# A change to a kernel

A Trainium2 kernel in Tile. Each change is traced through the code before it is run; then its result is given, and at the end why.

## The inputs

The reference program's inputs, by name, type and shape:

~~~text
x: float32 [4, 256, 64, 64]
L0_conv_smooth_w: float32 [256, 256, 3, 3]
L0_conv_smooth_b: float32 [256]
L0_conv_gn1_w: float32 [256]
L0_conv_gn1_b: float32 [256]
L0_conv_g_w: float32 [128, 256]
L0_conv_g_b: float32 [128]
L0_conv_theta_w: float32 [128, 256]
L0_conv_theta_b: float32 [128]
L0_conv_phi_w: float32 [128, 256]
L0_conv_phi_b: float32 [128]
L0_conv_w_w: float32 [256, 128]
L0_conv_w_b: float32 [256]
L0_conv_gn2_w: float32 [256]
L0_conv_gn2_b: float32 [256]
L1_conv_g_norm: float32 [1, 256, 1, 1]
L1_conv_w_qkv: float32 [384, 256]
L1_conv_w_out: float32 [256, 128]
L1_conv_b_out: float32 [256]
L1_conv_g_out: float32 [1, 256, 1, 1]
L2_conv_Wd1: float32 [8, 256]
L2_conv_bd1: float32 [8]
L2_conv_Wd2: float32 [2304, 8]
L2_conv_bd2: float32 [2304]
L2_conv_Wp1: float32 [8, 256]
L2_conv_bp1: float32 [8]
L2_conv_Wp2: float32 [65536, 8]
L2_conv_bp2: float32 [65536]
L2_conv_bias: float32 [256]
L3_conv_experts: float32 [4, 256, 256, 1, 1]
L3_conv_w1: float32 [64, 256]
L3_conv_w2: float32 [4, 64]
~~~

## The kernel

This version passes the check below. Parts that the changes do not touch are left out, as marked.

~~~python
from contextlib import ExitStack
import concourse.bass as bass
import concourse.tile as tile
from concourse import mybir
from concourse.masks import make_identity
from concourse._compat import with_exitstack
F32 = mybir.dt.float32
AF = mybir.ActivationFunctionType
ALU = mybir.AluOpType
AX = mybir.AxisListType
P = 128
NH = 2
HW = 64
N = HW * HW
CH = 1024
# ... lines 16 to 24 left out
TY, MY, TX, MX = 6, 4, 6, 4
IY, IX = HW // MY, HW // MX
TX1, MX1 = 4, 2
IX1 = HW // MX1
RW = MX * (IX + 1)
HP, HT = 32, 3
NC3 = -(-N // 512 // HT)
class Chain:
    def __init__(self, layers, rate=1.0, held=()):
        self.layers, self.rate, self.due = layers(self), rate, []
        self.held, self.unsettled = held, []
    def fill(self, n):
        for _ in range(min(n, len(self.held))):
            self.unsettled.append(self.held.pop(0)())
    def settle(self):
        for f in self.unsettled:
            f()
        self.unsettled = []
    def later(self, n, f):
        self.due.append((n, f))
    def pending(self):
        while self.due:
            yield 1
    def tick(self):
        due = [(k - 1, f) for k, f in self.due]
        self.due = [d for d in due if d[0] > 0]
        for k, f in due:
            if k <= 0:
                f()
    def steps(self):
# ... lines 55 to 60 stand in the diff
                    yield
                    self.tick()
@with_exitstack
def conv_preact_fast(ctx: ExitStack, tc: tile.TileContext, guard, x, wc, wtpg, ww, wqkv, wout, w1cat, wd2,
                     bd2, wp2, bp2, experts, rw1, rw2, vec, btp, bg, bo, b1cat, out):
    nc = tc.nc
    B = x.shape[0]
    cp = ctx.enter_context(tc.tile_pool(name="const", bufs=1))
    wk = ctx.enter_context(tc.tile_pool(name="work", bufs=1))
# ... lines 70 to 88 left out
    def add_by_dma(o, i):
        nc.gpsimd.dma_start(out=o, in_=i, accum_op=ALU.add)
    xp = cp.tile([P, NH, HW + 2, HW], F32, name="xp")
    big_all = cp.tile([P, NH, (HW + 2) * RW], F32, name="big")
    big = big_all[:, :, 0:N]
    tpg = cp.tile([P, 3, N], F32, name="tpg")
    ra = cp.tile([P, NH, IY, RW], F32, name="ra")
    rt = cp.tile([P, NH, IY, RW], F32, name="rt")
# ... lines 97 to 99 left out
    qT = x_cols[:, 0, :]
# ... lines 101 to 153 left out
    same = cp.tile([HT * HP, 2 * R], F32, name="same")
# ... lines 155 to 178 left out
    rows_d = tc.dram_tile([TY, P, NH, 3, NH * P], F32, name="rows_d")
    filters = tc.dram_tile([TY, P, TX - 2, NH, NH * P], F32, name="filters")
# ... lines 181 to 185 left out
    rc = big.rearrange("p h (i n) -> p h i n", n=MY * HW)[:, :, :, 2 * HW:3 * HW + 2]
# ... lines 187 to 206 left out
    def keep(rows):
        for a in rows:
            nc.sync.dma_start(out=rows_d[a], in_=u1[:, a].rearrange("p h (j o) -> p h j o", j=3))
    def filter_across(a):
# ... lines 211 to 213 left out
        if a == 2:
            t = k4("both_u").rearrange("p (b h o) -> p b h o", b=2, h=NH)
            both = [t[:, b] for b in range(2)]
        else:
            both = [k2("both_u").rearrange("p (h o) -> p h o", h=NH) if a == 4 else filter_tile("both_u") for _ in range(2)]
        nc.scalar.mul(mid, ends[:, :, 1], 0.5)
        tt(s, ends[:, :, 0], ends[:, :, 2], ALU.add)
        stt(both[0], s, 0.5, mid, ALU.mult, ALU.add)
        stt(both[1], s, 0.5, mid, ALU.mult, ALU.subtract)
        def of(k):
            return both[k - 1] if k in (1, 2) else ends[:, :, 0 if k == 0 else 2]
        return lambda k, oh, h: of(k)[:, h, bass.ts(oh, P)]
    def filters_across(w):
        n = NH * 3 * NH * P
        def load(a):
            t = big[:, a % 2, 0:n].rearrange("p (h j o) -> p h j o", h=NH, j=3)
            nc.sync.dma_start(out=t, in_=rows_d[a])
# ... lines 231 to 233 left out
        for a in range(TY):
            t = loaded[a]
            f = big[:, a % 2, n:n + (TX - 2) * NH * NH * P].rearrange("p (k h o) -> p k h o", k=TX - 2, h=NH)
            first, mid, last = (t[:, :, j, :] for j in range(3))
            for op, *args in ((tt, f[:, 0], first, last, ALU.add), (tt, f[:, 1], f[:, 0], mid, ALU.subtract),
                              (tt, f[:, 0], f[:, 0], mid, ALU.add), (stt, f[:, 2], last, 4.0, first, ALU.mult, ALU.add),
# ... lines 240 to 243 left out
            if a + 2 < TY:
                loaded.append(load(a + 2))
            nc.sync.dma_start(out=filters[a], in_=f)
    def stats_tile():
        return sp.tile([P, NH, 8, 6], F32, name="st")
# ... lines 249 to 252 left out
        return mv
    def group_finish(st, avg, eps, shift=None, between=()):
        mv, late = st() if callable(st) else aggregated(st), None
        if isinstance(mv, tuple):
# ... lines 257 to 263 stand in the diff
            var = late()
        else:
            var = mv[:, :, 1]
        gm = sp.tile([P, NH], F32, name="gm")
        nc.vector.tensor_copy(gm, pm[:, 0:NH])
        ev = sp.tile([P, NH], F32, name="ev")
        tt(ev, mv[:, :, 0], gm, ALU.subtract)
        tt(ev, ev, ev, ALU.mult)
# ... lines 272 to 278 stand in the diff
        nc.vector.tensor_scalar(rstd, pv[:, 0:NH], eps, None, ALU.add)
        rsqrt(rstd, rstd)
        for f in between[1:]:
            f()
        return mv, gm, rstd
    def norm_bias(gm, rstd, shift):
        nb = sp.tile([P, NH], F32, name="nb")
        tt(nb, shift, gm, ALU.subtract)
        tt(nb, nb, rstd, ALU.mult)
        return nb
    def affine(gm, rstd, gw, gb, before, factor):
        sc = sp.tile([P, NH], F32, name="sc")
        sh = sp.tile([P, NH], F32, name="sh")
        tt(sc, rstd, gw, ALU.mult)
        tt(sh, before, gm, ALU.subtract)
        tt(sh, sh, sc, ALU.mult)
        tt(sh, sh, gb, ALU.add)
        if factor != 1.0:
            nc.vector.tensor_scalar(sc, sc, factor, None, ALU.mult)
            nc.vector.tensor_scalar(sh, sh, factor, None, ALU.mult)
        return sc, sh
    def negated(gm, rstd):
        nb = sp.tile([P, NH], F32, name="nb")
        stt(nb, gm, -1.0, rstd, ALU.mult, ALU.mult)
        return nb
    xs_d = tc.dram_tile([B, NH, P, N], F32, name="xs_d")
    wy_d = tc.dram_tile([B, NH, P, N], F32, name="wy_d")
    image = big.rearrange("p h (i k x) -> p h i k x", k=MY, x=HW)
    planar = big_all.rearrange("p h (y x) -> p h y x", x=RW)
    PIXEL = (50, 0, 17, 34, 51, 1)
    outs = x_cols.rearrange("p h (j k n) -> p h k j n", j=MX, k=MY)
    rt_outs = rt.rearrange("p h y x -> p h (y x)")[:, :, 0:N // MY].rearrange("p h (j n) -> p h j n", j=MX)
    def inside(t):
        return t[:, :, :, 1:HW + 1]
    def down(a, image, A, T, prior=None):
        mul, add, sub = ALU.mult, ALU.add, ALU.subtract
        def rows_of(k, h):
            return image[:, h, k:k + MY * (IY - 1) + 1:MY, :]
# ... lines 317 to 327 left out
    def down_plain(a, to, prior=None):
        return down(a, xp, inside(to), rt[:, :, :, 0:HW], None if prior is None else inside(prior))
    def across_plain(k, rows):
# ... lines 331 to 333 left out
        first, second, op = ((0, 2, ALU.subtract), (1, 2, ALU.add), (2, 1, ALU.subtract), (1, 3, ALU.subtract))[k]
        tt(v.rearrange("p (h y x) -> p h y x", h=NH, x=IX1), col(first), col(second), op)
        return v
    ACROSS1 = (1, 2, 0, 3)
    PAIRS = ((1, 2), (3, 4), (0, 5))
    def across(pair):
        v = k4("v").rearrange("p (k n) -> p k n", k=2)
        mul, add, sub = ALU.mult, ALU.add, ALU.subtract
        rows = ra.rearrange("p h y x -> p (h y) x")
        def col(j):
            return rows[:, :, PIXEL[j]:PIXEL[j] + IX]
        def cols(j):
            return rows[:, :, PIXEL[j]:PIXEL[j] + 2 * (IX + 1)].rearrange("p r (k i) -> p k r i", k=2)[:, :, :, 0:IX]
        vt = v.rearrange("p k (r i) -> p k r i", i=IX)
        one, two = v[:, 0], v[:, 1]
        def each(j, f, *other):
            return [(stt, vt[:, i], col(j + i), f, other[i], mul, add) for i in range(2)]
        ops = {0: lambda: each(2, -5.0, col(4), col(5)) + each(0, 4.0, vt[:, 0], vt[:, 1]),
               1: lambda: each(1, -4.0, col(3), col(4)) + [(tt, one, one, two, add), (stt, two, two, 2.0, one, mul, sub)],
               3: lambda: [(tt, vt, cols(3), cols(1), sub), (stt, one, one, 2.0, two, mul, add),
                           (stt, two, two, 2.0, one, mul, sub)]}
# ... lines 355 to 361 stand in the diff
        if a == 2:
            return [(tt, y1, y1, t, ALU.subtract), (stt, y2, t, 2.0, y1, ALU.mult, ALU.add), (tt, y0, y0, y2, ALU.add)]
        if a == 4:
            return [(tt, y3, y3, t, ALU.subtract), (stt, t, t, 2.0, y3, ALU.mult, ALU.add), (tt, y0, y0, t, ALU.add),
# ... lines 366 to 368 left out
    def joiner(st, factor=None):
        dst, one = [None] * NH, [None] * NH
        def stats(k):
            for oh in range(NH):
                for s in range(2):
                    nc.vector.bn_stats(st[:, oh, 2 * k + s, :], image[:, oh, bass.ts(s, IY // 2), k, :])
        def take(a, oh):
            here = a in (0, 1, 3) or a == 2 and factor is not None
            dst[oh] = image[:, oh, :, a, :] if here else k4("t").rearrange("p (y x) -> p y x", x=HW)
        def products(a, k, v, u):
            ps = [bank("ps_conv") for _ in range(NH)]
            for oh in range(NH):
                for h in range(NH):
                    nc.tensor.matmul(ps[oh], u(oh, h), v[:, bass.ts(h, 512)], start=(h == 0), stop=(h == NH - 1))
                if k == 1:
                    one[oh] = k2("one").rearrange("p (y x) -> p y x", x=IX1)
                    p = ps[oh].rearrange("p (y x) -> p y x", x=IX1)
                    if factor is None:
# ... lines 387 to 390 left out
        def joined(a, k, ps):
            for oh in range(NH):
# ... lines 393 to 396 left out
                if k == 2 and factor is not None:
# ... lines 398 to 407 left out
        def row_products(a, rows):
            banks = []
            for oh in range(NH):
                if a != 5:
                    take(a, oh)
                for s in range(2):
# ... lines 414 to 418 left out
                    if a == 5:
                        banks.append((image[:, oh, bass.ts(s, RB), 3, :], ps))
# ... lines 421 to 423 left out
        def operations(a, oh, t):
            return joining(a, [image[:, oh, :, j, :] for j in range(MY)], t)
# ... lines 426 to 429 left out
    def planar_joiner(st):
        parts = {}
        def stats(k):
            for oh in range(NH):
                for s in range(2):
                    nc.vector.bn_stats(st[:, oh, 2 * k + s, :], outs[:, oh, k, bass.ts(s, 2), :])
        def products(pair, v, u):
            banks = []
            for i in range(2):
                ps = bank("ps_conv")
                for oh in range(NH):
                    for h in range(NH):
                        nc.tensor.matmul(ps[:, bass.ts(oh, IY * IX)], u[i][:, h, bass.ts(oh, P)],
                                         v[:, i, bass.ts(h, IY * IX)], start=(h == 0), stop=(h == NH - 1))
                banks.append(ps)
            if pair != (0, 5):
                parts[pair] = k4("sums").rearrange("p (k n) -> p k n", k=2)
                nc.scalar.mul(parts[pair][:, 0], banks[0], -1 / 6 if pair == (1, 2) else 1 / 24)
            return banks
        def joined(a, pair, ps, end):
            def put(*terms):
                to = outs[:, :, a] if a < 4 else rt_outs
                for j, f, t, other in terms:
                    t, other = (None if z is None else z.rearrange("p (h n) -> p h n", h=NH) for z in (t, other))
                    o = to[:, :, j]
                    stt(o, t, f, o if other is None else other, ALU.mult, ALU.add)
            if pair == (0, 5):
                put((0, 0.25, ps[0], None), (3, 1.0, ps[1], None))
            elif not end:
                s = parts[pair]
                f = -1 / 6 if pair == (1, 2) else 1 / 24
                stt(s[:, 1], ps[1], -f, s[:, 0], ALU.mult, ALU.add)
                stt(s[:, 0], ps[1], f, s[:, 0], ALU.mult, ALU.add)
            else:
                near, far = parts[1, 2], parts[3, 4]
                put(*((j, f, far[:, j % 2], near[:, j % 2]) for j, f in enumerate((1.0, 2.0, 4.0, 8.0))))
            return [outs[:, oh, a] if a < 4 else rt_outs[:, oh] for oh in range(NH)]
        def operations(a, oh, t):
            return joining(a, [outs[:, oh, j] for j in range(MY)], t)
# ... lines 469 to 472 left out
    def input_stats():
        st = stats_tile()
# ... lines 475 to 478 left out
        return (yield from group_finish(st, avg8, 1e-5))
    def normalise_planar(gm, rstd):
        nb = negated(gm, rstd)
        for t in (planar[:, :, 0, :], planar[:, :, HW + 1, :],
                  planar.rearrange("p h y (r i) -> p (h y) r i", r=MX)[:, :, :, IX:IX + 1]):
            nc.gpsimd.memset(t, 0.0)
        for q in range(4):
            for h in range(NH):
                rows = slice(q * HW // 4, (q + 1) * HW // 4)
                src = xin[:, h, rows, :].rearrange("p y (i r) -> p y r i", r=MX)
                to = planar[:, h, rows.start + 1:rows.stop + 1, :].rearrange("p y (r i) -> p y r i", r=MX)[:, :, :, 0:IX]
                if h == 0:
                    nc.vector.tensor_scalar(to, src, gm[:, 0:1], rstd[:, 0:1], ALU.subtract, ALU.mult)
                else:
                    nc.scalar.activation(to, src, AF.Identity, bias=nb[:, h:h + 1], scale=rstd[:, h:h + 1])
            yield 1
    def normalise(gm, rstd):
        nb = negated(gm, rstd)
        for q in range(4):
            rows = bass.ts(q, HW // 4)
            nc.vector.tensor_scalar(xin[:, 0, rows, :], xin[:, 0, rows, :], gm[:, 0:1], rstd[:, 0:1],
                                    ALU.subtract, ALU.mult)
            nc.scalar.activation(xin[:, 1, rows, :], xin[:, 1, rows, :], AF.Identity,
                                 bias=nb[:, 1:2], scale=rstd[:, 1:2])
            yield 0.5
# ... lines 504 to 532 stand in the diff
        for c in (0, HW + 1):
            nc.gpsimd.memset(ra[:, :, :, c:c + 1], 0.0)
        st = stats_tile()
        products, joined, _, rows_joined, joining, stats = joiner(st, 0.5)
        PRODUCTS = [(a, k) for a in range(TY) for k in ACROSS1]
        rest = []
        def some(n):
            for _ in range(min(n, len(rest))):
                op, *args = rest.pop(0)
                op(*args)
        def multiply(a, k, v, u):
            ps = products(a, k, v, u)
            if k != 1:
                w.later(1, lambda: join(a, k, ps))
        def join(a, k, ps):
            dst = joined(a, k, ps)
            if k == 3 and a == 4:
                for oh in range(NH):
                    rest.extend(joining(a, oh, dst[oh]))
                for j in range(4):
                    w.later(1 + j, lambda: some(3))
                for j in range(3):
                    w.later(5 + j, lambda j=j: stats(j))
            elif k == 3 and a == 2:
                for oh in range(NH):
                    rest.extend(joining(a, oh, dst[oh]))
                for j in range(3):
                    w.later(1 + j, lambda: some(2))
            elif k == 3:
                some(len(rest))
                for oh in range(NH):
                    w.later(1, lambda oh=oh: rows_joined(a, oh, dst[oh]))
        def load_filters(i):
            a, k = PRODUCTS[i]
            u = load_filter(a, k, 3)
            return lambda oh, h: u[:, h, bass.ts(oh, P)]
        us = load_filters(0)
        copy_x(b)
        for i, (a, k) in enumerate(PRODUCTS):
# ... lines 572 to 575 left out
            v, u = across_plain(k, ra), us
            if i + 1 < len(PRODUCTS):
                us = load_filters(i + 1)
            w.later(1, lambda a=a, k=k, v=v, u=u: multiply(a, k, v, u))
# ... lines 580 to 586 stand in the diff
        st = stats_tile()
        products, joined, rows_joined, joining, stats = planar_joiner(st)
        PRODUCTS = [(a, pair) for a in range(TY) for pair in PAIRS]
        rest = []
        def some(n):
# ... lines 592 to 599 stand in the diff
            if pair == (3, 4):
                if a == 5:
                    some(len(rest))
                w.later(1, lambda: joined(a, pair, ps, True))
            elif pair == (1, 2):
                pass
            elif a == 4:
                for oh in range(NH):
                    rest.extend(joining(a, oh, dst[oh]))
                for j in range(4):
                    w.later(1 + j, lambda: some(3))
                for j in range(3):
                    w.later(5 + j, lambda j=j: stats(j))
            elif a == 2:
                for oh in range(NH):
                    rest.extend(joining(a, oh, dst[oh]))
                for j in range(3):
                    w.later(1 + j, lambda: some(2))
            else:
# ... lines 619 to 628 stand in the diff
                pace = 1.8 if a == 5 else 0.87
# ... lines 630 to 646 stand in the diff
                op(*args)
        def across_all(a, rows):
            return [(a, k, across_plain(k, rows), lambda oh, h, k=k: u[a](k, oh, h)) for k in ACROSS1]
        filter_down((0,))
        _, gm, rstd = yield from input_stats()
        yield from normalise(gm, rstd)
        st = stats_tile()
        products, joined, row_products, rows_joined, _, stats = joiner(st)
# ... lines 655 to 670 left out
        last = [(a, k, products(a, k, v, f)) for a, k, v, f in across_all(2, ra)]
        for row, rows in ((3, rc), (4, rb)):
# ... lines 673 to 677 left out
            for i, (a, k, v, f) in enumerate(this):
                if i + 1 < TX1:
                    t = joined(*last[i + 1])
# ... lines 681 to 684 left out
            last = this
        y3 = row_products(5, ra)
        for i in range(1, TX1):
            t = joined(*last[i])
# ... lines 689 to 691 left out
        def half(oh, k):
            for s in range(2):
                nc.vector.bn_stats(st[:, oh, k // 3 * 2 + s, :], image[:, oh, bass.ts(s, IY // 2), k, :])
        for oh in range(NH):
# ... lines 696 to 699 left out
            for k in (1, 2):
                for i, f in enumerate((AF.Identity, AF.Square)):
                    nc.scalar.activation(k4("about").rearrange("p (y x) -> p y x", x=HW), image[:, oh, :, k, :], f,
                                         bias=minus[:, oh:oh + 1], accum_out=sums[:, i, oh, k - 1:k])
# ... lines 704 to 708 left out
        def moments():
            mv = sp.tile([P, NH, 2], F32, name="mv")
            both = sp.tile([P, 2, NH], F32, name="both_m", bufs=1)
# ... lines 712 to 714 left out
            nc.vector.tensor_reduce(both, sums, AX.X, ALU.add)
            nc.vector.tensor_scalar(both, both, 1.0 / N, None, ALU.mult)
# ... lines 717 to 719 left out
            tt(var, var, sq, ALU.add)
            stt(var, var, 0.5, both[:, 1, :], ALU.mult, ALU.add)
            stt(mean, mean, 0.5, both[:, 0, :], ALU.mult, ALU.add)
            tt(sq, mean, mean, ALU.mult)
# ... lines 724 to 730 stand in the diff
            for k in (1, 0):
                ps = bank("ps_tp")
                for h in range(NH):
                    nc.tensor.matmul(ps, wtpg_s[:, h, k, :], big[:, h, cols], start=(h == 0), stop=(h == NH - 1))
                nc.scalar.activation(tpg[:, k, cols], ps, AF.Identity, bias=btp_s[:, k:k + 1])
            ps = bank("ps_g").rearrange("p (j o) -> p j o", o=P)
            for j in range(4):
                for h in range(NH):
# ... lines 739 to 744 stand in the diff
    sum_d = tc.dram_tile([B * NQ, P, 512], F32, name="sum_d")
    rec_d = tc.dram_tile([B * NQ, 512], F32, name="rec_d")
    res_st = cp.tile([P, NH, NQ, 6], F32, name="res_st")
    joint = cp.tile([P, NH, NQ], F32, name="joint")
# ... lines 749 to 752 left out
    def residual_known():
        nc.vector.tensor_scalar(factors[:, 0, :], vec_s[:, V_G2W, :], 0.1, None, ALU.mult)
        nc.vector.tensor_scalar(factors[:, 1, :], vec_s[:, V_G2B, :], 0.1, None, ALU.mult)
        res_mv.append(sp.tile([P, NH, 2], F32, name="rmv", bufs=1))
# ... lines 757 to 759 left out
    def attend(b):
        probs, todo = {}, []
        st = wy_stats[b] = sp.tile([P, NH, 8, 6], F32, name="wy_st")
        def multiply(q, h, wt, xc):
            nc.vector.scalar_tensor_tensor(xc[:, h, :], wt[:, h, :], pivot_in[:, h:h + 1], xc[:, h, :], ALU.add, ALU.mult,
                                           accum_out=joint[:, h, q:q + 1])
        def with_residual(q, wt, xc):
# ... lines 767 to 771 left out
            if q < NQ - 1:
                for h in range(NH):
                    multiply(q, h, wt, xc)
            else:
                last_block.extend(lambda h=h: multiply(q, h, wt, xc) for h in range(NH))
# ... lines 777 to 784 left out
        def residual_block(q):
            t = k4("xc").rearrange("p (h n) -> p h n", h=NH)
            nc.sync.dma_start(out=t, in_=xs_d[b].rearrange("h p n -> p h n")[:, :, bass.ts(q, 512)])
# ... lines 788 to 792 left out
        def projected(q, wt, xc):
# ... lines 794 to 796 left out
            if b == B - 1:
                with_residual(q, wt, xc)
        def ended_by_dram(q, py, tot):
# ... lines 800 to 808 left out
            for _ in range(6):
# ... lines 810 to 833 left out
        def ended(q, py, tot, xc):
# ... lines 835 to 842 left out
            if at == B * NQ - 1:
                yt = k2("yt")
                nc.scalar.copy(yt, py)
                banks = [bank("ps_wy") for _ in range(NH)]
# ... lines 847 to 869 left out
        for i in range(NQ * NM):
# ... lines 871 to 883 left out
            if b == B - 1 and q == NQ - 1 and m == 9:
                xc = residual_block(q)
            if b == B - 1 and q == NQ - 1 and m in (12, 14):
# ... lines 887 to 893 left out
        for t in todo:
            for _ in t:
                yield
    def nonlocal_out(w, b, big, k4, xs_in):
        PARTS = [(c, h) for c in range(N // CH) for h in range(NH)]
        def load_parts(i):
            c, h = PARTS[i]
            wy = (k4 if xs_in is None else pool4)("wy")
            nc.sync.dma_start(out=wy, in_=wy_d[b, h, :, bass.ts(c, CH)])
            if xs_in is not None:
                return wy, xs_in[:, h, bass.ts(c, CH)]
            xs = k4("xs")
            nc.sync.dma_start(out=xs, in_=xs_d[b, h, :, bass.ts(c, CH)])
            return wy, xs
        parts = [load_parts(i) for i in range(2 if xs_in is None else 4)]
        bias = vec_s[:, V_WB, :]
        st, between = stats_tile(), ()
# ... lines 911 to 916 stand in the diff
            wy, xs = parts[i]
            stt(big[:, h, bass.ts(c, CH)], wy, sc[:, h:h + 1], xs, ALU.mult, ALU.add)
        if xs_in is not None:
            mean = sp.tile([P, NH, 1], F32, name="mean_in", bufs=1)
# ... lines 921 to 923 left out
            sc = sp.tile([P, NH], F32, name="sc_in", bufs=1)
# ... lines 925 to 927 left out
            tt(off, off, bias, ALU.subtract)
# ... lines 929 to 932 left out
            tt(sc, rstd, factors[:, 0, :], ALU.mult)
            tt(off, off, sc, ALU.mult)
            tt(mean[:, :, 0], off, res_shift, ALU.add)
            w.fill(1)
            def variance():
                tt(var, wmv[:, :, 1], sc, ALU.mult)
                stt(var, cov, 2.0, var, ALU.mult, ALU.add)
                tt(var, var, sc, ALU.mult)
                tt(var, var, rmv[:, :, 1], ALU.add)
                return var
            def shift():
                tt(sh, bias, gm, ALU.subtract)
                tt(sh, sh, sc, ALU.mult)
                tt(sh, sh, factors[:, 1, :], ALU.add)
            def on_the_way():
                for s in range(2):
                    for h in range(NH):
                        cols = bass.ts(s, 512)
                        wy, xs = parts[h]
                        stt(big[:, h, cols], wy[:, cols], sc[:, h:h + 1], xs[:, cols], ALU.mult, ALU.add)
# ... lines 953 to 955 left out
                for c in range(1, N // CH):
                    if c > 1:
                        parts.extend(load_parts(2 * c + h) for h in range(NH))
                        yield
                    for h in range(NH):
                        added(2 * c + h, sc)
                    yield
            return (lambda: (mean, variance)), (sh, shift), on_the_way()
        sc, sh = affine(gm, rstd, vec_s[:, V_G2W, :], vec_s[:, V_G2B, :], bias, 0.1)
        w.fill(2)
        for i, (c, h) in enumerate(PARTS):
            added(i, sc)
            if i + 2 < len(PARTS):
                parts.append(load_parts(i + 2))
            yield 0.6
            for s in range(2):
                nc.vector.bn_stats(st[:, h, 2 * c + s, :], big[:, h, bass.ts(2 * c + s, 512)])
# ... lines 973 to 975 left out
    def linear_attention(w, b, big, qT, k4, st, sh, sums):
        alone = sums is not None
        if alone:
# ... lines 979 to 982 left out
            _, gm, rstd = yield from group_finish(st, avg8, 1e-5, None, (lambda: next(sums), at_last))
        else:
            _, gm, rstd = yield from group_finish(st, avg8, 1e-5, sh)
        nb = norm_bias(gm, rstd, sh)
        pctx = bank("ps_ctx")
        NC = N // 512
# ... lines 989 to 996 stand in the diff
            banks = []
            for s in range(2):
                ps = bank("ps_xt").rearrange("p (j c) -> p j c", j=2)
                for j in range(2):
                    for h in range(NH):
                        nc.tensor.transpose(ps[:, j, bass.ts(h, P)], xg[:, h, bass.ts(2 * s + j, P)], ident)
                for j in range(2):
                    nc.scalar.activation(junk()[:, 0:NH * P], ps[:, j, :], AF.Square, accum_out=rinv[:, 2 * s + j:2 * s + j + 1])
                banks.append(ps)
# ... lines 1006 to 1015 left out
        def product(xg, j):
            ps = bank("ps_qk")
            for h in range(NH):
                nc.tensor.matmul(ps[:, 0:2 * HID], xg[:, h, bass.ts(j, P)], wqkv_s[:, h, 0:2 * HID],
                                 start=(h == 0), stop=(h == NH - 1))
            return ps
        def qk_of(xg, rinv, first=()):
            qk = k4("qk").rearrange("p (j o) -> p j o", j=4)
            for j in range(4):
                ps = first[j] if j < len(first) else product(xg, j)
                nc.scalar.activation(qk[:, j, :], ps[:, 0:2 * HID], AF.Exp, scale=rinv[:, j:j + 1])
# ... lines 1027 to 1033 left out
        def context(c, qk, xt):
# ... lines 1035 to 1037 left out
            nc.scalar.copy(qT[:, bass.ts(c, 512)], pt)
            for j in range(4):
                nc.tensor.matmul(pctx[:, 0:NH * P + 1], qk[:, j, HID:2 * HID], xt[:, j, :],
                                 start=(c == 0 and j == 0), stop=(c == NC - 1 and j == 3))
        if alone:
# ... lines 1043 to 1051 stand in the diff
        last = None
        for c in range(NC):
            if c + 1 < NC:
                ahead = normed(c + 1)
            if alone:
                next(sums, None)
            yield 0.5
            this = (yield from qk_of(xg, rinv, first)), xt
            first = ()
            if c + 1 < NC:
                xg = ahead
                rinv, banks = turned(xg)
            if last is not None:
                context(c - 1, *last)
            if c + 1 < NC:
                xt = tokens(rinv, banks)
            last = this
        yield 1
        context(NC - 1, *last)
        w.fill(1)
        rk = sp.tile([P, 1], F32, name="rk", bufs=1)
# ... lines 1073 to 1097 stand in the diff
            banks = []
            for s in range(2):
                ps = bank("ps_o").rearrange("p (j o) -> p j o", j=2)
                for j in range(2):
                    nc.tensor.matmul(ps[:, j, :], qT[:, bass.ts(4 * c + 2 * s + j, P)], w2, start=True, stop=True)
                for j in range(2):
                    nc.scalar.activation(junk()[:, 0:NH * P], ps[:, j, :], AF.Square, accum_out=zr[:, 2 * s + j:2 * s + j + 1])
                banks.append(ps)
# ... lines 1106 to 1109 left out
        def scaled(zr, banks):
            z = k4("z").rearrange("p (j o) -> p j o", j=4)
            if alone:
                for j in range(4):
                    src = banks[j // 2][:, j % 2, :]
                    if j < 3:
                        nc.scalar.activation(z[:, j, :], src, AF.Copy, scale=zr[:, j:j + 1])
# ... lines 1117 to 1120 left out
            for j in (2, 3):
                nc.scalar.activation(z[:, j, :], banks[1][:, j - 2, :], AF.Copy, scale=zr[:, j:j + 1])
            return z
        def added(c, z, halves=range(NH)):
            cols = bass.ts(c, 512)
            for h in halves:
# ... lines 1127 to 1129 left out
                stt(big[:, h, cols], pt, gains[:, 1, h:h + 1], big[:, h, cols], ALU.mult, ALU.add)
                nc.vector.bn_stats(st[:, h, c, :], big[:, h, cols])
        if alone:
            this, last = outputs(0), None
            root(this[0])
            for c in range(NC):
                after = outputs(c + 1) if c + 1 < NC else None
                if after is not None:
                    root(after[0])
                z = scaled(*this)
                if last is not None:
                    added(c - 1, last)
                this, last = after, z
# ... lines 1143 to 1146 left out
            added(NC - 1, last)
            w.fill(2)
            return st
        last = None
        for c in range(NC):
# ... lines 1152 to 1154 left out
            if last is not None:
                added(c - 1, last)
            last = scaled(*zb)
            w.settle()
            if c in (2, 4):
                w.fill(1)
            yield 0.6
        yield 1
        added(NC - 1, last)
# ... lines 1164 to 1169 stand in the diff
        nb = norm_bias(gm, rstd, sh)
        off = sp.tile([P, NH], F32, name="off")
        tt(off, gm, sh, ALU.subtract)
        w1n = sp.tile([P, NH, HP], F32, name="w1n", bufs=1)
# ... lines 1174 to 1189 left out
        def hidden(g):
            blocks = list(range(g * HT, min((g + 1) * HT, N // 512)))
            ps = bank("ps_h")
            for h in range(NH):
                for t, c in enumerate(blocks):
                    nc.tensor.matmul(ps[bass.ts(t, HP), :], w1n[:, h, :], big[:, h, bass.ts(c, 512)],
                                     start=(h == 0), stop=(h == NH - 1))
            rows = slice(0, len(blocks) * HP)
            nc.scalar.activation(junk()[rows, :], ps[rows, :], AF.Relu, bias=b1n[rows, :], accum_out=hs[rows, g:g + 1])
        for c in range(N // 512):
# ... lines 1200 to 1202 left out
            normed = xin[:, h, bass.ts(q, CH // HW), :], big[:, h, bass.ts(q, CH)].rearrange("p (y x) -> p y x", x=HW)
            if diag is not None and (h == 1 or q > 1):
                nc.vector.tensor_scalar(*normed, rstd[:, h:h + 1], nb[:, h:h + 1], ALU.mult, ALU.add)
            else:
                nc.scalar.activation(*normed, AF.Identity, bias=nb[:, h:h + 1], scale=rstd[:, h:h + 1])
# ... lines 1208 to 1226 left out
        if diag is None:
            st = stats_tile()
        else:
            sums = sp.tile([P, 2, NH, N // 512], F32, name="sums", bufs=1)
            def st():
                both = sp.tile([P, 2, NH], F32, name="both_m", bufs=1)
                mv = sp.tile([P, NH, 2], F32, name="mv")
                nc.vector.tensor_reduce(both, sums, AX.X, ALU.add)
                nc.vector.tensor_scalar(both, both, 1.0 / N, None, ALU.mult)
                tt(pivot, pivot, both[:, 0, :], ALU.add)
                tt(pivot, pivot, pivot, ALU.mult)
                tt(mv[:, :, 1], both[:, 1, :], pivot, ALU.subtract)
                nc.vector.tensor_copy(mv[:, :, 0], both[:, 0, :])
# ... lines 1240 to 1271 left out
        def taps(i, some=TAPS, over=slice(0, CH // HW)):
# ... lines 1273 to 1391 left out
    def mixed(w, b, big, k4, st, sh, held):
# ... lines 1393 to 1396 left out
        mv, gm, rstd = yield from group_finish(st, avg8, 1e-5, sh)
# ... lines 1398 to 1439 left out
        def bias():
# ... lines 1441 to 1446 left out
        def multiply(ps, c, oh, h):
            nc.tensor.matmul(ps, wm[h][:, bass.ts(oh, P)], big[:, h, bass.ts(c, 512)], start=(h == 0), stop=(h == NH - 1))
# ... lines 1449 to 1457 left out
        def product(c, oh):
            ps = bank("ps_ex")
            for h in range(NH):
                multiply(ps, c, oh, h)
            return adder(ps, c, oh)
        pieces = [(c, oh) for c in range(N // 512) for oh in range(NH)]
        if held is not None:
            bias()
            for c, oh in pieces:
                held.append(lambda c=c, oh=oh: lambda added=product(c, oh): added()())
            return
        w.settle()
        first = [bank("ps_ex") for _ in range(4)]
        for h in range(NH):
            for ps, (c, oh) in zip(first, pieces):
                multiply(ps, c, oh, h)
            if h == 0:
                bias()
        stores = []
        for i, (c, oh) in enumerate(pieces):
            stores.append((adder(first[i], c, oh) if i < len(first) else product(c, oh))())
            if i >= 2:
                stores.pop(0)()
            yield 0.1
        for store in stores:
            w.later(1, store)
    def tail(b, big, qT, k4=k4, diag=None, xs_in=None, held=None):
        def layers(w):
            st, sh, sums = yield from nonlocal_out(w, b, big, k4, xs_in)
            st = yield from linear_attention(w, b, big, qT, k4, st, sh, sums)
            st, sh = yield from generated(w, b, big, k4, st, sh if sums is None else sh[0], diag)
            if b + 2 < B:
                load_x(b + 2)
            elif b + 2 == B:
                for h in range(NH):
                    for q in range(2):
                        half_image = bass.ts(q, N // 2)
                        nc.sync.dma_start(out=x_cols[:, h, half_image], in_=xs_d[b + 1, h, :, half_image])
            yield from mixed(w, b, big, k4, st, sh, held)
        return layers
    def both(*parts):
        def layers(w):
            for part in parts:
                yield from part(w)
        return layers
    def run(*steps):
        import sys as _s
        n = 0
        left = 0
        for _ in steps[0]:
            for s in steps[1:]:
                r = next(s, "end")
                n += r != "end"
                left += r == "end"
        print("STEPS", n, "after end", left, file=_s.stderr)
# ... lines 1513 to 1519 left out
    with tc.manual_schedule(engines={E.PE, E.Activation, E.DVE, E.Pool, E.SP}):
        run(Chain(convolve_first).steps())
        run(project())
        for b in range(B - 1):
            attention = attend(b)
            parts = [tail(b - 1, big, qT), lambda w: convolve(w, b + 1)] if b > 0 else [
# ... lines 1526 to 1532 stand in the diff
            import sys as _s
            print("LEFT", k, file=_s.stderr)
            run(project(), attention)
        held = []
# ... lines 1537 to 1543 stand in the diff
            pass
        next(last)
        for part, _ in enumerate(attention):
            if part == 0:
                end.fill(2)
        run(last)
        assert not held and not end.unsettled
@with_exitstack
def conv_preact_general(ctx: ExitStack, tc: tile.TileContext, x, wc, wtpg, ww, wqkv, wout, w1cat, wd2,
                       bd2, wp2, bp2, experts, rw1, rw2, vec, btp, bg, bo, b1cat, out):
    nc = tc.nc
    B = x.shape[0]
    cp = ctx.enter_context(tc.tile_pool(name="const", bufs=1))
    slots = ctx.enter_context(tc.tile_pool(name="slots", bufs=9))
# ... lines 1558 to 1563 left out
        return slots.tile([P, N], F32, tag="slot", name=name)
# ... lines 1565 to 1570 left out
    def load_x(b):
        halves = []
        for h in range(NH):
            t = slot(f"x_{b}_{h}")
# ... lines 1575 to 1577 left out
            halves.append(t)
# ... lines 1579 to 1623 left out
        st = sp.tile([P, NH, 8, 6], F32, name="st")
# ... lines 1625 to 1639 left out
        rstd = sp.tile([P, NH], F32, name="rstd")
# ... lines 1641 to 1644 left out
    def affine(gm, rstd, gw, gb, factor):
        sc = sp.tile([P, NH], F32, name="sc")
        sh = sp.tile([P, NH], F32, name="sh")
# ... lines 1648 to 1669 left out
    def image(t):
        return t.rearrange("p (y x) -> p y x", x=HW)
    def attention(b, theta, phi, g):
# ... lines 1673 to 1716 left out
    def layer0(b, r):
        _, gm, rstd = group_stats(r, avg8, 1e-5)
# ... lines 1719 to 1736 left out
        _, gm, rstd = group_stats(xs, avg32, 1e-5)
        sc, sh = affine(gm, rstd, vec_s[:, V_G1W, :], vec_s[:, V_G1B, :], 1.0)
        for c in range(N // CH):
            for h in range(NH):
                cols = bass.ts(c, CH)
                nc.scalar.activation(xs[h][:, cols], xs[h][:, cols], AF.Relu,
                                     bias=sh[:, h:h + 1], scale=sc[:, h:h + 1])
# ... lines 1744 to 1778 left out
        _, gm, rstd = group_stats(wy, avg32, 1e-5)
        sc, sh = affine(gm, rstd, vec_s[:, V_G2W, :], vec_s[:, V_G2B, :], 0.1)
        for h in range(NH):
            for c in range(N // CH):
                cols = bass.ts(c, CH)
                nc.scalar.activation(wy[h][:, cols], wy[h][:, cols], AF.Identity,
                                     bias=sh[:, h:h + 1], scale=sc[:, h:h + 1])
                nc.vector.tensor_tensor(r[h][:, cols], r[h][:, cols], wy[h][:, cols], ALU.add)
    def layer1(b, r):
        NB = N // P
        _, gm, rstd = group_stats(r, avg8, 1e-5)
        xg = normalised(r, gm, rstd, f"xg_{b}")
# ... lines 1791 to 1804 left out
        for j2 in range(NB // 2):
# ... lines 1806 to 1814 left out
            for s in range(2):
                j = 2 * j2 + s
                nc.scalar.activation(v[:, bass.ts(j, HID)], ps[:, s, bass.ts(2, HID)], AF.Copy,
                                     scale=rinv[:, j:j + 1])
        qT = slot(f"qT_{b}")
# ... lines 1820 to 1889 left out
    def layer2(b, r):
        wp2_s = slot(f"wp2_{b}").rearrange("p (r o) -> p r o", r=R)
        nc.sync.dma_start(out=wp2_s, in_=wp2)
        _, gm, rstd = group_stats(r, avg8, 1e-5)
# ... lines 1894 to 1946 left out
    def layer3(b, r):
        ex = slot(f"ex_{b}")[:, 0:NE * NH * NH * P].rearrange("p (k o) -> p k o", k=NE)
        nc.sync.dma_start(out=ex, in_=experts)
        mv, gm, rstd = group_stats(r, avg8, 1e-5)
# ... lines 1951 to 1974 left out
        xg = normalised(r, gm, rstd, f"xn3_{b}")
# ... lines 1976 to 1993 left out
def conv_preact_kernel(ctx: ExitStack, tc: tile.TileContext, *args):
    nc = tc.nc
    B = args[0].shape[0]
# ... lines 1997 to 2045 left out
def kernel(**inputs):
# ... lines 2047 to 2053 left out
    for name, a in _laid_out({k: _np.asarray(v) for k, v in inputs.items()}).items():
        a = _np.ascontiguousarray(a)
        arrays[f"in_{name}_dram"] = a
        args.append(nc.dram_tensor(f"in_{name}_dram", a.shape, _mybir.dt.from_np(a.dtype), kind="ExternalInput").ap())
    shape = inputs["x"].shape
    args.append(nc.dram_tensor("out_0_dram", (shape[0], NH * P, N), _mybir.dt.float32, kind="ExternalOutput").ap())
# ... lines 2060 to 2063 left out
~~~

## The check

Each version is built for the chip and then run in the instruction-level simulator with its race detector on. The run must end, and the outputs must be finite and agree with the reference within bounds. A version can fail by a data race, a semaphore race, a deadlock, NaN or inf, wrong values, a read of memory that it has not written, or a refusal by the build. The simulator fills memory that was never written with NaN and refuses most reads of bytes that still belong to an earlier tile. Tile gives a tile its slot at its first write; tiles of one tag take their slots in the order in which the code first writes them, while other ready work may be reordered; a deadlock over slots is found when the kernel is built.

## Change 1, to the kernel above

~~~diff
--- before.py
+++ after.py
@@ -55,6 +55,11 @@
         credit = 0.0
         for part in (self.layers, self.pending()):
             for n in part:
+                if n is None:
+                    credit += self.rate - 1
+                    yield
+                    self.tick()
+                    continue
                 credit += n * self.rate
                 while credit >= 1:
                     credit -= 1
@@ -257,7 +262,7 @@
             mv, late = mv
         if shift is not None:
             tt(mv[:, :, 0], mv[:, :, 0], shift, ALU.add)
-        yield 1
+        yield None
         pm = bank("pm")
         nc.tensor.matmul(pm[:, 0:NH], avg, mv[:, :, 0], start=True, stop=True)
         if late is not None:
@@ -272,7 +277,7 @@
         tt(ev, ev, var, ALU.add)
         for f in between[0:1]:
             f()
-        yield 1
+        yield None
         pv = bank("pv")
         nc.tensor.matmul(pv[:, 0:NH], avg, ev, start=True, stop=True)
         rstd = sp.tile([P, NH], F32, name="rstd")
@@ -355,7 +360,7 @@
         return v, ops[pair[0]]()
     def load_filter(a, k, last):
         u = filter_tile("u")
-        nc.sync.dma_start(out=u, in_=rows_d[a, :, :, 0 if k == 0 else 2] if k in (0, last) else filters[a, :, k - 1])
+        (nc.scalar if last == 3 else nc.sync).dma_start(out=u, in_=rows_d[a, :, :, 0 if k == 0 else 2] if k in (0, last) else filters[a, :, k - 1])
         return u
     def joining(a, y, t):
         y0, y1, y2, y3 = y
@@ -504,29 +509,29 @@
     def copy_x(b):
         for h in range(NH):
             nc.sync.dma_start(out=xs_d[b, h], in_=x[b, bass.ts(h, P), :])
-    def normed_relu(w, b, st):
+    relus = []
+    def normed_relu(b, st, hops=0):
         bias = vec_s[:, V_SB, :]
+        for _ in range(hops):
+            yield None
         _, gm, rstd = yield from group_finish(st, avg32, 1e-5, bias)
         sc, sh = affine(gm, rstd, vec_s[:, V_G1W, :], vec_s[:, V_G1B, :], bias, 1.0)
-        if b == 1:
-            for s in range(2):
-                tiles = bass.ts(s, IY // 2)
-                for h in range(NH):
-                    for k in range(MY):
-                        nc.scalar.activation(
-                            image[:, h, tiles, k, :].rearrange("p i (t j) -> p i j t", j=MX),
-                            outs[:, h, k].rearrange("p j (i t) -> p i j t", t=IX)[:, tiles], AF.Relu,
-                            bias=sh[:, h:h + 1], scale=sc[:, h:h + 1])
-                        yield 0.5
-                    cols = bass.ts(s, N // 2)
-                    w.later(1, lambda h=h, cols=cols: add_by_dma(xs_d[b, h, :, cols], big[:, h, cols]))
-            return
-        for c in range(N // CH):
+        def piece(c, h):
             cols = bass.ts(c, CH)
-            for h in range(NH):
+            if b == 1:
+                tiles = bass.ts(c, IY // 4)
+                for k in range(MY):
+                    nc.scalar.activation(
+                        image[:, h, tiles, k, :].rearrange("p i (t j) -> p i j t", j=MX),
+                        outs[:, h, k].rearrange("p j (i t) -> p i j t", t=IX)[:, tiles], AF.Relu,
+                        bias=sh[:, h:h + 1], scale=sc[:, h:h + 1])
+            else:
                 nc.scalar.activation(big[:, h, cols], big[:, h, cols], AF.Relu, bias=sh[:, h:h + 1], scale=sc[:, h:h + 1])
-                w.later(1, lambda h=h, cols=cols: add_by_dma(xs_d[b, h, :, cols], big[:, h, cols]))
-                yield 0.3
+            add_by_dma(xs_d[b, h, :, cols], big[:, h, cols])
+        relus.extend(lambda c=c, h=h: piece(c, h) for c in range(N // CH) for h in range(NH))
+        for _ in range(NH):
+            relus.pop(0)()
+        yield None
     def convolve(w, b):
         _, gm, rstd = yield from input_stats()
         yield from normalise(gm, rstd)
@@ -580,7 +585,7 @@
             yield 0.8
         yield from w.pending()
         stats(3)
-        yield from normed_relu(w, b, st)
+        yield from normed_relu(b, st, 1)
     def convolve_second(w):
         _, gm, rstd = yield from input_stats()
         yield from normalise_planar(gm, rstd)
@@ -592,8 +597,9 @@
             for _ in range(min(n, len(rest))):
                 op, *args = rest.pop(0)
                 op(*args)
-        def multiply(a, pair, v, u):
+        def multiply(a, pair, v, u, after):
             ps = products(pair, v, u)
+            after()
             w.later(1, lambda: join(a, pair, ps))
         def join(a, pair, ps):
             dst = joined(a, pair, ps, False)
@@ -619,10 +625,13 @@
                 some(len(rest))
                 for oh in range(NH):
                     w.later(1, lambda oh=oh: rows_joined(a, oh, dst[oh]))
-        def load_filters(i):
-            a, pair = PRODUCTS[i]
-            return [load_filter(a, k, 5) for k in pair]
-        us = load_filters(0)
+        def load_one(us, i, n):
+            if i < len(PRODUCTS):
+                a, pair = PRODUCTS[i]
+                us.append(load_filter(a, pair[n], 5))
+        us = []
+        for n in range(2):
+            load_one(us, 0, n)
         copy_x(1)
         for i, (a, pair) in enumerate(PRODUCTS):
             if pair == PAIRS[0]:
@@ -630,17 +639,16 @@
                 for op, *args in down(a, planar, ra, rt, ra):
                     op(*args)
                     yield 0.75 * pace
-            (v, ops), u = across(pair), us
-            if i + 1 < len(PRODUCTS):
-                us = load_filters(i + 1)
+            (v, ops), u, us = across(pair), us, []
+            load_one(us, i + 1, 0)
             for op, *args in ops:
                 op(*args)
                 yield 0.4 * pace
-            w.later(1, lambda a=a, pair=pair, v=v, u=u: multiply(a, pair, v, u))
+            w.later(1, lambda a=a, pair=pair, v=v, u=u, after=lambda us=us, i=i: load_one(us, i + 1, 1): multiply(a, pair, v, u, after))
             yield pace
         yield from w.pending()
         stats(3)
-        yield from normed_relu(w, 1, st)
+        yield from normed_relu(1, st, 1)
     def convolve_first(w):
         def go(ops):
             for op, *args in ops:
@@ -724,7 +732,7 @@
             tt(var, var, sq, ALU.subtract)
             tt(mean, mean, minus, ALU.subtract)
             return mv
-        yield from normed_relu(w, 0, moments)
+        yield from normed_relu(0, moments)
     def project():
         for c in range(N // 512):
             cols = bass.ts(c, 512)
@@ -739,6 +747,8 @@
                     nc.tensor.matmul(ps[:, j, :], big[:, h, bass.ts(4 * c + j, P)], wtpg_s[:, h, 2, :],
                                      start=(h == 0), stop=(h == NH - 1))
             tt(g[:, cols].rearrange("p (j o) -> p j o", o=P), ps, bg_s.unsqueeze(1).to_broadcast([P, 4, P]), ALU.add)
+            if relus:
+                relus.pop(0)()
             yield
     NM = N // CH * 4
     wy_stats = {}
@@ -911,6 +921,8 @@
         if xs_in is not None:
             yield 1
             between = last_block
+        else:
+            yield None
         wmv, gm, rstd = yield from group_finish(wy_stats[b], avg32, 1e-5, bias, between)
         def added(i, sc):
             c, h = PARTS[i]
@@ -989,8 +1001,11 @@
         def normed(c):
             cols = bass.ts(c, 512)
             xg = k4("xg").rearrange("p (h n) -> p h n", h=NH)
-            nc.scalar.activation(xg[:, 0, :], big[:, 0, cols], AF.Identity, bias=nb[:, 0:1], scale=rstd[:, 0:1])
-            nc.vector.tensor_scalar(xg[:, 1, :], big[:, 1, cols], rstd[:, 1:2], nb[:, 1:2], ALU.mult, ALU.add)
+            for h in range(NH):
+                if h == 1 and (c == 0 or not alone):
+                    nc.vector.tensor_scalar(xg[:, h, :], big[:, h, cols], rstd[:, h:h + 1], nb[:, h:h + 1], ALU.mult, ALU.add)
+                else:
+                    nc.scalar.activation(xg[:, h, :], big[:, h, cols], AF.Identity, bias=nb[:, h:h + 1], scale=rstd[:, h:h + 1])
             return xg
         def turned(xg):
             rinv = sp.tile([P, 4], F32, name="rinv", bufs=4)
@@ -1043,9 +1058,11 @@
             w.fill(1)
         w.settle()
         xg, first = normed(0), ()
+        if not alone:
+            yield None
         rinv, banks = turned(xg)
         if alone:
-            first = [product(xg, 0)]
+            first = [product(xg, j) for j in range(2)]
             next(sums)
         xt = tokens(rinv, banks)
         yield 1
@@ -1073,25 +1090,25 @@
         nc.vector.reciprocal(rk, pctx[:, NH * P:NH * P + 1])
         cx = k2("cx")[:, 0:NH * P]
         nc.vector.tensor_scalar(cx, pctx[:, 0:NH * P], rk, None, ALU.mult)
-        yield 1
+        yield None
         pt = bank("ps_cx")
         for h in range(NH):
             nc.tensor.transpose(pt[:, bass.ts(h, P)], cx[:, bass.ts(h, P)], ident)
         cxT = k2("cxT")[:, 0:NH * P]
         nc.scalar.copy(cxT, pt[:, 0:NH * P])
-        yield 1
+        yield None
         pe = bank("ps_cm")
         for h in range(NH):
             nc.tensor.matmul(pe[:, 0:P], wqkv_s[:, h, 2 * HID:3 * HID], cxT[:, bass.ts(h, P)], start=(h == 0), stop=(h == NH - 1))
         cmT = k2("cmT")[:, 0:P]
         tt(cmT, pe[:, 0:P], avg32, ALU.mult)
-        yield 1
+        yield None
         pw = bank("ps_w2")
         nc.tensor.matmul(pw[:, 0:NH * P], cmT, wout_s, start=True, stop=True)
         w2 = k2("w2")[:, 0:NH * P]
         stt(w2, pw[:, 0:NH * P], HD * float(HD) ** -0.5, bo_s, ALU.mult, ALU.add)
         w.settle()
-        yield 1
+        yield None
         st = stats_tile()
         def outputs(c):
             zr = sp.tile([P, 4], F32, name="zr", bufs=3)
@@ -1164,6 +1181,8 @@
         return st
     TAPS = [(i, j) for i in range(3) for j in range(3) if (i, j) != (1, 1)]
     def generated(w, b, big, k4, st, sh, diag):
+        if diag is None:
+            yield None
         mv, gm, rstd = yield from group_finish(st, avg8, 1e-5, sh)
         pivot = sp.tile([P, NH], F32, name="pivot", bufs=1)
         tt(pivot, sh, mv[:, :, 0], ALU.subtract)
@@ -1526,7 +1545,7 @@
                 scale_weights, filters_across, convolve_second]
             if b == 0:
                 load_x(1)
-            run(Chain(both(*parts), 1.22 if b == 0 else 0.86).steps(), attention)
+            run(Chain(both(*parts), 1.34 if b == 0 else 0.845).steps(), attention)
             k = 0
             while next(attention, False):
                 k += 1
@@ -1537,7 +1556,7 @@
         spare = [t.rearrange("p h y x -> p h (y x)")[:, h, 0:CH] for t in (ra, rt) for h in range(NH)]
         diag = tpg[:, NH, 0:9 * P].rearrange("p (k q) -> p k q", k=9)
         attention = attend(B - 1)
-        run(Chain(tail(B - 2, big, qT, held=held), 1.24).steps(), attention)
+        run(Chain(tail(B - 2, big, qT, held=held), 1.2).steps(), attention)
         end = Chain(tail(B - 1, tpg[:, 0:NH, :], tpg[:, NH, :], in_turns(spare, k4), diag, x_cols), held=held)
         last = end.steps()
         while next(attention, False):
~~~

### Trace

1. Hunks in order.
   - `steps` gains a `None` branch: one step plus `rate - 1` credit.
   - `group_finish` yields `None` twice.
   - `load_filter` uses the Activation queue when `last == 3` (tag "u", `rows_d`, `filters`).
   - `normed_relu` loses `w`, queues eight pieces in `relus` and runs two of them (`big`, `outs`, `xs_d`, `sc`, `sh`).
   - `convolve` and `convolve_second` pass `hops=1`; `convolve_second` splits its filter load into `load_one` (tag "u").
   - `convolve_first` changes its call.
   - `project` pops one piece per trip.
   - `nonlocal_out`, `linear_attention` and `generated` gain `None` yields.
   - `normed` moves h=1 to ScalarE when `alone` and c>0.
   - `first` holds two products (PSUM "ps_qk").
   - Four yields around `cx`…`w2` become `None`.
   - Chain rates become 1.34, 0.845 and 1.2.

2. The `None` branch. Could a `None` reach `credit += n * self.rate`? The new test stands before that line and ends in `continue`. Each `None` gives one yield at once and `rate - 1` credit, so its total is `rate`, as for `yield 1`. At 0.845 the credit falls by 0.155 and may go below zero; `while credit >= 1` then simply does not run. `self.tick()` is called, so `later` entries advance. The generators that now yield `None` are reached through `yield from` inside the layers that `Chain.steps` consumes. `on_the_way` is driven separately by `next(sums)`, and its bare yields are not altered. Closed.

3. `load_filter` on ScalarE's queue. Plain F32 to F32 from DRAM to SBUF is legal there: the Trainium skill's DMA page lists DMAs issued from ACT as HWDGE, with only casts and accumulation reserved for GpSimd. `rows_d` and `filters` are written by `nc.sync`. Issuing from another queue gives no order by itself, but both are `tc.dram_tile`s, so Tile tracks the write and read and emits the wait. Could the ACT queue block on the slot of "u"? The slot's last read is a matmul traced earlier, and whatever that matmul needs was traced earlier too. The load still precedes `multiply` of the same trip by the same distance as before. No cycle.

4. `relus`: does `project` read columns not yet rectified? Order of pieces: (0,0),(0,1),(1,0),(1,1),(2,0),(2,1),(3,0),(3,1), each 1024 columns of one h.
   - `normed_relu` pops the first two: columns 0 to 1023, both halves.
   - `project` c=0 reads 0–511, then pops (1,0); c=1 reads 512–1023, then pops (1,1).
   - c=2 reads 1024–1535, where both halves are done; it pops (2,0), and c=3 pops (2,1).
   - c=4 reads from 2048, done; c=4 and c=5 pop (3,0) and (3,1); c=6 and c=7 read 3072–4095, done.

   After c=5 the list is empty, and `run` exhausts `steps[0]`, so no piece leaks into the next image. `run(project())` follows `convolve_first`, and `run(project(), attention)` follows each chain that ends in `convolve` or `convolve_second`. Every column is rectified once, before its reader.

5. Shapes for b=1. `image` has i=16, k=4, x=64. `bass.ts(c, IY // 4)` takes 4 of 16 i, that is 4·256 = 1024 columns, the same as `bass.ts(c, CH)`. The operand becomes [128, 4, 4, 16] on both sides, four dimensions as before. The four k together fill the 1024 columns that `add_by_dma` then reads. Matches.

6. Longer lives. The queued pieces read `sc`, `sh` and, for b=1, `outs` (a view of `x_cols`) during `project`. Does anything overwrite them first? `convolve` or `convolve_second` is the last part of its chain, and the next printed `affine` is in a later tail. `x_cols` as `qT` is written in `linear_attention`, and `load_x(b + 2)` is called in `tail`; both come after `project`. For b=0 `load_x(1)` stands after `run(project())`. Rotation of `sc` and `sh` therefore has its last read traced before the next writer of the tag.

7. `xs_d`: `copy_x(b)` is traced early, and `add_by_dma` of each piece later on Pool, over disjoint column ranges. The skill's DMA page warns that an accumulate holds nothing between read and write; the copy is an earlier write to the same DRAM tile, which Tile orders by semaphore. Readers (`nonlocal_out`, the `x_cols` reload, `residual_block`) are traced after the project run that pops the pieces. Closed.

8. `load_one`. Before the loop `us` holds both of trip 0.
   - Trip 0: `u` is that list, `us=[]`, `load_one(us, 1, 0)` appends the first of trip 1. The lambda captures this `us` and i=0. At the next tick `multiply` runs the products of trip 0, then `after()` appends the second of trip 1.
   - Is the list complete before `products` indexes `u[1]` in trip 1? `multiply` of trip 1 is queued later and due later, and `yield pace` gives 0.87·1.34 = 1.17, at least one tick.
   - A middle trip, i=8, repeats this.
   - The last, i=17, calls `load_one(us, 18, …)`, which is bounded by `len(PRODUCTS)` = 18.

   Append order is n=0 then n=1, matching `PAIRS`. Live "u" tiles: three before `multiply`, two once trip i's matmuls have read theirs, then the second of the next pair. Formerly four were live, so slots suffice.

9. `first` with two products: `pctx`, two "ps_xt" and two "ps_qk" make five live banks of eight. `qk_of` reads `first[0]` and `first[1]` before calling `product(xg, 2)`. It runs only when `alone`, where `run(last)` follows the attention loop, so attention holds none. `j < len(first)` handles two. The definition of `bank` is left out; any grouping tighter than the eight banks is not visible.

10. `normed`: ScalarE Identity with `nb` and `rstd` columns of the same h equals the DVE form. SBUF operands with [128,1] pointers are legal.

11. Pacing. `yield None` after `normed(0)` holds one `xg` plus what was held before; the later loop holds `xg`, `ahead`, `xt` and `qk` across yields, so this is no new peak. The `None` in `nonlocal_out` holds the same two loaded parts that `group_finish` already holds across its yields. Could attention be exhausted before `end.fill(2)` and trip `assert not held`? The chain gains three units while its rate falls from 1.24 to 1.2; near 100 units that is slightly fewer steps than before against at least 128 attention steps. `while next(attention, False)` consumes the difference. The exact totals are in lines left out.

12. Weighing. No printed line gives a fault. The riskiest access is `project` reading `big` while pieces are still queued; the pop order in step 4 closes it. What remains is slot interleaving under the new rates, whose pool sizes are left out. The forecast is that the version passes.

Verdict before the run: it passes the check (chance of passing: 83 in 100).

### Result

The version passed the check.

## Why change 1 passed

A near version deadlocked:

~~~text
DeadlockException: Deadlock detected!
Tile u_2470 (needed by I-2471, InstDMACopy from kernel.py::363) is waiting for a slot of tag 'u' (without tag= or offset=, a tile's tag is its name) of pool 'work' (bufs=3); all of that tag's slots are held by u_2288, u_2290, u_2468.
If the tiles on a line above must be live at the same time, raise bufs= for their tag or give some of them another tag.
  line 2076, in kernel: with _tile.TileContext(nc) as tc:
~~~

From that version to this one:

~~~diff
--- before.py
+++ after.py
@@ -598,6 +598,7 @@
                 op, *args = rest.pop(0)
                 op(*args)
-        def multiply(a, pair, v, u):
+        def multiply(a, pair, v, u, after):
             ps = products(pair, v, u)
+            after()
             w.later(1, lambda: join(a, pair, ps))
         def join(a, pair, ps):
@@ -625,8 +626,11 @@
                 for oh in range(NH):
                     w.later(1, lambda oh=oh: rows_joined(a, oh, dst[oh]))
-        def load_filters(i):
-            a, pair = PRODUCTS[i]
-            return [load_filter(a, k, 5) for k in pair]
-        us = load_filters(0)
+        def load_one(us, i, n):
+            if i < len(PRODUCTS):
+                a, pair = PRODUCTS[i]
+                us.append(load_filter(a, pair[n], 5))
+        us = []
+        for n in range(2):
+            load_one(us, 0, n)
         copy_x(1)
         for i, (a, pair) in enumerate(PRODUCTS):
@@ -636,11 +640,10 @@
                     op(*args)
                     yield 0.75 * pace
-            (v, ops), u = across(pair), us
-            if i + 1 < len(PRODUCTS):
-                us = load_filters(i + 1)
+            (v, ops), u, us = across(pair), us, []
+            load_one(us, i + 1, 0)
             for op, *args in ops:
                 op(*args)
                 yield 0.4 * pace
-            w.later(1, lambda a=a, pair=pair, v=v, u=u: multiply(a, pair, v, u))
+            w.later(1, lambda a=a, pair=pair, v=v, u=u, after=lambda us=us, i=i: load_one(us, i + 1, 1): multiply(a, pair, v, u, after))
             yield pace
         yield from w.pending()
~~~

The tightest place is tag `u`, which the message gives `bufs=3`. Tile gives a slot at the first write.

The near version called `us = load_filters(i + 1)` before `multiply` of trip i was emitted, asking for two tiles while trip i's pair was still unread: four tiles for three slots. The message shows it: `u_2288`, `u_2290` and `u_2468` hold the slots and `u_2470` waits. By their numbers they are likely a current pair and the first of the next.

The wait alone need not be fatal, since later matmuls would free the pair. Likely those matmuls depended on something behind the blocked DMA on the `nc.sync` queue; the message names no such instruction. The kernel before the change has the same four-tile demand and no printed hunk alters `bufs`. Its different pacing and order likely kept work off that cycle; not run apart from the whole.

Now `load_one(us, i + 1, 0)` takes the third slot. The second load stands in `after()`, behind `products(pair, v, u)`, so its slot depends on matmuls already emitted. `yield pace` gives at least 0.87 * 1.34 = 1.166, hence one tick, so `multiply` runs before the next trip's load.

On a chip. No chip run of this version is shown, and a pass in the simulator leaves that open.

The trace in hindsight. Step 8 decided it: it followed `load_one` through the trips and found at most three tiles before `multiply`. Its closing reason is false: "Formerly four were live, so slots suffice." The message gives three slots, so four could never be live; four were requested, and the fourth load waited. Three suffice because three is the new peak and `after()` follows the matmuls. Its count "two once trip i's matmuls have read theirs" is also off by one: both tiles of trip i are then free, so one is left, and `after()` makes it two. The pass settles the doubts on pacing in step 11 and banks in step 9 for this build. Step 9 rested on the left-out `bank`. Step 11's "near 100 units" and "at least 128 attention steps" rested on left-out lines.

To carry over. When loads of the next filters run ahead of the matmuls that free the current ones, count requested tiles against `bufs` and check that each load beyond the free slots is emitted after those matmuls; an earlier version that passed with more requests does not prove that many slots.
